# A change to a kernel

A Trainium2 kernel in raw Bass. Each change is traced through the code before it is run; then its result is given, and at the end why.

## The inputs

From the reference program:

~~~python
kernel_name = 'mk_adaln_d2_jaxref_r8_f3b044'
~~~

The reference program's inputs, by name, type and shape:

~~~text
L0_attn_x: float32 [32, 256, 128]
L0_attn_W_qkv: float32 [384, 128]
L0_attn_b_qkv: float32 [384]
L0_attn_W_out: float32 [128, 128]
L0_attn_b_out: float32 [128]
L0_ffn_Wr: float32 [128, 8]
L0_ffn_W1: float32 [8, 128, 512]
L0_ffn_W2: float32 [8, 512, 128]
L0_c: float32 [32, 128]
L0_wmod: float32 [128, 768]
L1_attn_ln_scale: float32 [128]
L1_attn_ln_bias: float32 [128]
L1_attn_wq: float32 [128, 128]
L1_attn_wk: float32 [128, 128]
L1_attn_wv: float32 [128, 128]
L1_ffn_rms_w: float32 [128]
L1_ffn_gate_w: float32 [8, 128]
L1_ffn_W1: float32 [8, 128, 512]
L1_ffn_b1: float32 [8, 512]
L1_ffn_W2: float32 [8, 512, 128]
L1_ffn_b2: float32 [8, 128]
L1_c: float32 [32, 128]
L1_wmod: float32 [128, 768]
~~~

## The kernel

This version passes the check below. Parts that the changes do not touch are left out, as marked.

~~~python
from contextlib import ExitStack
import concourse.bass as bass
from concourse import mybir
F32 = mybir.dt.float32
BF16 = mybir.dt.bfloat16
I32 = mybir.dt.int32
ACT = mybir.ActivationFunctionType
ALU = mybir.AluOpType
AX = mybir.AxisListType
P = 128
B, S, D = 32, 256, 128
NT = S // P
H, HD = 16, 8
HH = H // 2
# ... lines 15 to 22 left out
REGION = B * S + TOK
SLOTS = {0: (2 * B * S + E * (TOK - 1)) // TOK, 1: (B * S + E * (TOK - 1)) // TOK}
SLOTS = {l: n + n % 2 for l, n in SLOTS.items()}
# ... lines 26 to 32 stand in the diff
EPS = 1e-5
EPS_IN = 1e-6
DVE_MARKS = (36, 42)
MIDST = (2, 4, 5, 7, 8, 10, 11, 13, 14)
EXP_SCALE = {0: (1.0, 2.0 ** -0.5), 1: (1.0, 1.0)}
class Signal:
    def __init__(self, handle, per):
        self.handle, self.per = handle, per
    def after(self, b, n=None):
        return 2 * self.per + b * self.per + (self.per if n is None else n)
class Transfers:
    def __init__(self, handles, dmas, begun=1):
        self.handles, self.step, self.begun = handles, 16 * dmas, begun
    def __getitem__(self, u):
        return self.handles[u]
    def start(self, eng):
        for h in self.handles:
            for x in h if isinstance(h, list) else [h]:
                eng.sem_inc(x, self.step * self.begun)
    def of(self, k):
        return self.step * (k + 1 + self.begun)
class Chain:
    def __init__(self, eng, handle):
        self.eng, self.handle, self.base, self.n = eng, handle, 0, 0
        self.meanwhile = None
    def link(self, ins):
        self.mark(ins)
        self.settle()
# ... lines 61 to 63 left out
    def settle(self):
# ... lines 65 to 67 left out
        self.eng.wait_ge(self.handle, self.base + self.n)
# ... lines 69 to 71 left out
    def apart(self):
        self.eng.sem_inc(self.handle, 1)
        self.n += 1
    def loop(self, i, per):
        self.base, self.n, self.entry, self.per = self.n_before + i * per, 0, self.n_before, per
    def before(self):
        self.n_before = self.base + self.n
    def done(self, times):
        assert self.n == self.per, (self.n, self.per)
        self.base, self.n = self.entry + times * self.per, 0
def build(nc, a, out):
    with ExitStack() as ctx:
        def sb(name, shape, dt=F32):
            return ctx.enter_context(nc.sbuf_tensor(name, shape, dt))
        def sem(name):
            return ctx.enter_context(nc.semaphore(name))
# ... lines 88 to 94 left out
        ident_b = sb("ident_b", [P, P], BF16)
        slope_ident = sb("slope_ident", [P, HH, P], BF16)
        dist = sb("dist", [P, 2, P], BF16)
# ... lines 98 to 108 left out
        q_scale = sb("q_scale", [P, 2])
# ... lines 110 to 114 left out
        cT = sb("cT", [P, 2, B])
        silu = sb("silu", [P, 2, B])
        wmod = sb("wmod", [P, 2, 6 * D])
        modT = [sb(f"modT{l}", [P, 6, B]) for l in range(2)]
        gob = sb("gob", [P, B])
        mod_sb = sb("mod_sb", [B, 6 * D])
# ... lines 121 to 124 left out
        X = [sb(f"X{u}", [P, NT, D]) for u in range(2)]
# ... lines 126 to 129 left out
        rs = [sb(f"rs{u}", [P, NT]) for u in range(2)]
        xn = [sb(f"xn{u}", [P, NT, D]) for u in range(2)]
        hT = [sb(f"hT{u}", [P, S]) for u in range(2)]
# ... lines 133 to 142 stand in the diff
        rsum = sb("rsum", [P, NT, 4])
        On = [sb(f"On{u}", [P, NT, H, HD]) for u in range(2)]
        OnT = sb("OnT", [P, S])
# ... lines 146 to 186 left out
        A = [ctx.enter_context(nc.psum_tensor(f"A{n}", [P, NT, S], F32)) for n in range(2)]
        Bp = [ctx.enter_context(nc.psum_tensor(f"B{n}", [P, 2, NT, S], F32)) for n in range(2)]
        M0 = ctx.enter_context(nc.psum_tensor("M0", [P, 512], F32))
        M1 = ctx.enter_context(nc.psum_tensor("M1", [P, 512], F32))
# ... lines 191 to 193 left out
        loads = [
            (ident[:, :], a["ident"]), (ident_b[:, :], a["ident_b"].bitcast(BF16)), (slope_ident[:, :, :], a["slope_ident"].bitcast(BF16)),
            (dist[:, :, :], a["dist"].bitcast(BF16)), (before_tri[:, :], a["before_tri"].bitcast(BF16)), (ones_b[:, :], a["ones_b"].bitcast(BF16)),
            (rev_iota[:, :, :], a["rev_iota"]), (region_row[:, :], a["region_row"]),
            (tile_iota[:, :, :], a["tile_iota"]),
            (token_ids[:, :, :], a["token_ids"]),
            (wq[:, :, :], a["wq"]), (wk[:, :, :], a["wk"]), (wv[:, :, :], a["wv"]), (wo[:, :], a["wo"]),
            (qk_bias[:, :], a["qk_bias"]), (q_scale[:, :], a["q_scale"]), (vo_bias[:, :], a["vo_bias"]),
# ... lines 202 to 219 stand in the diff
                    sp.wait_ge(moded, 8 * (l + 1))
                    sp.dma_start(mod_rows[l], mod_sb[:, :]).then_inc(mod_out, 16)
                    sp.wait_ge(mod_out, 16 * (l + 1))
                sp.wait_ge(stack_loaded, 16 * len(stack_rows))
# ... lines 224 to 228 left out
            def _(pe):
                pe.wait_ge(ready, 1)
                for l in range(2):
                    if l:
                        pe.wait_ge(moded, 8)
                    for j in range(6):
                        pe.matmul(M0[:, j * B:(j + 1) * B], wmod[:, l, j * D:(j + 1) * D], silu[:, l, :],
                                  start=True, stop=True)
                    pe.matmul(A[0][0:B, :, :].rearrange("p t s -> p (t s)"), silu[:, l, :], wmod[:, l, 0:512],
                              start=True, stop=True)
                    pe.matmul(A[1][0:B, 0, :], silu[:, l, :], wmod[:, l, 512:768], start=True, stop=True)\
                        .then_inc(modp, 1)
                pe.matmul(M1[:, 0:1], wo[:, :], vo_bias[:, 0:1], start=True, stop=True).then_inc(modp, 1)
# ... lines 242 to 249 stand in the diff
                ch.n = 2
                for u in range(2):
                    ch.mark(dve.memset(vals[u][:, :, :, HD:HD + 1], 1.0))
# ... lines 253 to 260 left out
                ch.mark(dve.tensor_tensor(qs_bias[:, :], qk_bias[:, 0:1], q_scale[:, 0:1], ALU.mult))
# ... lines 262 to 265 left out
                for l in range(2):
# ... lines 267 to 279 left out
                    for j in (GA, GB):
                        for g, t in ((m[:, j, :], qk[:, 0, 0:B]), (mod_sb[:, j * D:(j + 1) * D], qk[0:B, 1, 0:D])):
# ... lines 282 to 296 left out
            combine(nc, locals())
DEPTH = 3
# ... lines 299 to 320 stand in the diff
        "X XR X1 st mv rs xn hT qk rem parts stack vals mx mneg mrow probs heads rsum On OnT yT "
        "st2 mv2 rs2 xn2 front_rows back_rows xh qs_bias h2 h3 h2T eps_col lg rt r1 sel slot_in token_ids run").split())
    A, Bp, M0, M1, M0b, ident, ident_b, slope_ident, dist = (g[n] for n in
        "A Bp M0 M1 M0b ident ident_b slope_ident dist".split())
    wq, wk, wv, wo, qk_bias, q_scale, modT, gob, gate_w, ln_cols = (g[n] for n in
        "wq wk wv wo qk_bias q_scale modT gob gate_w ln_cols".split())
    before_tri, ones_b, rev_iota, mod_rows, gathered, x_view, region_row = (g[n] for n in
        "before_tri ones_b rev_iota mod_rows gathered x_view region_row".split())
    gb_row, ones_col, lnrow, Y, expert_out, XR, a, w1, w2, b1, b2 = (g[n] for n in
        "gb_row ones_col lnrow Y expert_out XR a w1 w2 b1 b2".split())
    n_choice = CHOICES[l]
    mod = modT[l]
    def sem(name):
        return nc.alloc_semaphore(f"L{l}_{name}")
    def signal(name, per):
        return Signal(sem(name), per)
    def signals(*names, per=1):
        return [signal(n, per) for n in names]
    weights_in, lin_in = sem("weights_in"), sem("lin_in")
    def transfers(name, dmas, begun=1):
        return Transfers([sem(f"{name}{u}") for u in range(2)], dmas, begun)
    x_in = transfers("x_in", 1)
    front_in = transfers("front_in", 4)
# ... lines 344 to 350 stand in the diff
    stats, xn_ready, qk_f32, x1_ready, stats2, xn2_ready, logits_read, slots_ready, pos_read = signals(
        "stats", "xn_ready", "qk_f32", "x1_ready", "stats2", "xn2_ready", "logits_read", "slots_ready", "pos_read")
    sel_ready, w_den = signals("sel_ready", "w_den")
    a_max, o_norm, m_split = signal("a_max", H), signal("o_norm", 4), signal("m_split", 2)
    rsqrt, h_ready, v_ready, onT_read, y_read, rsqrt2, h2T_read, w_exp = signals(
        "rsqrt", "h_ready", "v_ready", "onT_read", "y_read", "rsqrt2", "h2T_read", "w_exp")
    mT_read, b_exp, o_read = signal("mT_read", 2), signal("b_exp", HH), signal("o_read", 4)
    xn_T, qk_proj, v_proj, on_T, y_proj, y_T, h2_T, logits, pos = signals(
        "xn_T", "qk_proj", "v_proj", "on_T", "y_proj", "y_T", "h2_T", "logits", "pos")
    a_scores, m_T, b_scores, pv, o_T = (signal("a_scores", H), signal("m_T", 2), signal("b_scores", HH),
                                        signal("pv", 4), signal("o_T", 4))
    split, h2_ready, scattered = signals("split", "h2_ready", "scattered")
# ... lines 363 to 366 left out
    dve_order, act_order, pool_order = sem("dve_order"), sem("act_order"), sem("pool_order")
    def start(eng, *sigs):
        for s in sigs:
            eng.sem_inc(s.handle, 2 * s.per)
    with nc.Block() as block:
        @block.sync
        def _(sp):
            def rows_of(view, b):
                return view[bass.ds(b, 1)].rearrange("o p t d -> (o p) t d")
            def mod_of(layer, b, first, n):
                return mod_rows[layer][bass.ds(b, 1), first * D:(first + n) * D]\
                    .rearrange("o (j d) -> o j d", j=n).broadcast_to([P, n, D])
            def load_front(b, k, u):
                if l == 0:
                    sp.wait_ge(xn_ready.handle, xn_ready.after(b - 2))
                    sp.dma_start(X[u][:, :, :], rows_of(x_view[0], b)).then_inc(x_in[u], 16)
                else:
                    sp.wait_ge(base_ready.handle, base_ready.after(b - 2))
                    sp.dma_start(X[u][:, :, :], rows_of(x_view[1], b)).then_inc(x_in[u], 16)
# ... lines 386 to 389 left out
            def load_back(b, k, u):
                sp.wait_ge(h2_ready.handle, h2_ready.after(b - 2))
                if l == 1:
                    sp.wait_ge(base_out[u], base_out.of(k))
                sp.dma_start(XR[u][:, :, :], rows_of(x_view[2 * l], b)).then_inc(back_in[u], 16)
                sp.dma_start(back_rows[u][:, :, :], mod_of(l, b, GA, 3)).then_inc(back_in[u], 16)
# ... lines 396 to 430 stand in the diff
                    load_front(*at(3))
# ... lines 432 to 438 stand in the diff
                    store_base(*at(1))
# ... lines 440 to 446 stand in the diff
            sp.wait_ge(weights_in, 16 * len(weights))
            for u in range(2):
                sp.wait_ge(x1_out[u], x1_out.of(B // 2 - 1))
                if l == 1:
                    sp.wait_ge(base_out[u], base_out.of(B // 2 - 1))
        @block.gpsimd
        def _(pool):
            start(pool, split, h2_ready, scattered, *([base_ready, x2_ready] if l else []))
            ch = Chain(pool, pool_order)
            def split_qk(b, k, u):
                pool.wait_ge(qk_f32.handle, qk_f32.after(b))
                for half in range(2):
                    pool.wait_ge(stack_in[u][half], stack_in.of(k - 1))
                p = parts[u]
# ... lines 461 to 464 left out
                pool.tensor_tensor(p[:, :, 2, :], rem[:, :, :], p[:, :, 1, :], ALU.subtract).then_inc(split.handle, 1)
            def add_experts(b, k, u):
                pool.wait_ge(x_in[u], x_in.of(k))
                pool.wait_ge(front_in[u], front_in.of(k))
# ... lines 469 to 471 left out
                pool.tensor_tensor(X[u][:, :, :], X[u][:, :, :], y[:, 0, :, :], ALU.add).then_inc(x2_ready.handle, 1)
            def residual_base(b, k, u):
# ... lines 474 to 476 left out
                pool.wait_ge(base_out[u], base_out.of(k - 1))
# ... lines 478 to 481 left out
                pool.tensor_tensor(h, h, X[u][:, :, :], ALU.add).then_inc(base_ready.handle, 1)
            def modulate(b, k, u):
                pool.wait_ge(xn2_ready.handle, xn2_ready.after(b))
                pool.wait_ge(back_in[u], back_in.of(k))
# ... lines 486 to 496 left out
                        pool.indirect_dma_start(gathered[l], bass.IndirectOffsetOnAxis(ap=slot_in[u][:, c, t:t + 1], axis=0),
                                                (h3 if l else h2)[u][:, t, :], None).then_inc(scat_out[u], 16)
# ... lines 499 to 505 stand in the diff
                    residual_base(*at(1))
                if l and at(-2):
                    modulate(*at(-2))
                if at(-2) and l == 0:
                    modulate(*at(-2))
                if at(-3):
                    scatter(*at(-3))
                if l and at(3):
                    add_experts(*at(3))
                if at(-3):
                    scatter_done(*at(-3))
            run_ticks(pool, tick, ch, 10 if l else 5)
        @block.scalar
        def _(act):
            start(act, rsqrt, h_ready, v_ready, onT_read, y_read, rsqrt2, h2T_read, w_exp, mT_read, b_exp, o_read, qk_f32)
# ... lines 521 to 536 left out
            def first_h(b, k, u):
                act.wait_ge(xn_T.handle, xn_T.after(b))
                act.wait_ge(v_proj.handle, v_proj.after(b - 2))
                act.activation(hT[u][:, :], M0[:, 0:S], ACT.Identity,
                               bias=ln_cols[:, 1:2] if l else mod[:, SA, bass.ds(b, 1)],
                               scale=ln_cols[:, 0:1] if l else mod[:, CA, bass.ds(b, 1)]).then_inc(h_ready.handle, 1)
            def read_qk(b, k, u):
                act.wait_ge(qk_proj.handle, qk_proj.after(b))
                act.wait_ge(split.handle, split.after(b - 1))
# ... lines 546 to 553 left out
                ins.then_inc(qk_f32.handle, 1)
            def values(b, k, u):
                act.wait_ge(v_proj.handle, v_proj.after(b))
                act.wait_ge(pv.handle, pv.after(b - 2))
                act.activation(vals[u][:, :, :, 0:HD],
                               M0[:, 0:NT * D].rearrange("p (t h d) -> p t h d", t=NT, h=H), ACT.Copy)\
                    .then_inc(v_ready.handle, 1)
            def max_rows(b, k, u, half):
                act.wait_ge(m_T.handle, m_T.after(b, half + 1))
                act.wait_ge(m_in[1 - u][half], m_in.of(k - 1 + u))
                act.activation(mrow[half][:, :], M0b[0:2 * HH, 2 * S:3 * S], ACT.Copy).then_inc(mT_read.handle, 1)
            def exps(b, k, u, c):
                act.wait_ge(b_scores.handle, b_scores.after(b, c + 1))
                g4 = c // 2
                act.wait_ge(pv.handle, pv.after(b, g4 - 1) if g4 >= 2 else pv.after(b - 1, g4 + 3))
                act.activation(probs[c % 4][:, :, :, :], Bp[c % 2][:, :, :, :], ACT.Exp,
                               scale=EXP_SCALE[l][c // 4]).then_inc(b_exp.handle, 1)
# ... lines 571 to 581 left out
            def second_h(b, k, u):
                act.wait_ge(h2_T.handle, h2_T.after(b))
                if l:
                    act.activation(h2T[:, :], M0[:, 0:S], ACT.Identity, scale=ln_cols[:, 2:3]).then_inc(h2T_read.handle, 1)
                else:
                    act.activation(h2T[:, :], M0[:, 0:S], ACT.Copy).then_inc(h2T_read.handle, 1)
            def weights(b, k, u):
                act.wait_ge(w_den.handle, w_den.after(b))
                if l:
# ... lines 591 to 597 stand in the diff
                def layer(n, step, off):
                    if l == n and at(off):
                        step(*at(off))
                def step(f, off, *args):
# ... lines 602 to 607 stand in the diff
                chunk(1)
# ... lines 609 to 615 stand in the diff
                layer(1, second_rsqrt, -2)
                layer(0, read_on, -2)
                chunk(4)
                layer(0, read_y, -2)
                step(head_sums, -1, 1)
                chunk(5)
                step(weights, -3)
                layer(0, second_rsqrt, -2)
                chunk(6)
                layer(1, inner_rsqrt, 2)
                layer(1, rms_rsqrt_of, -2)
                step(head_sums, -1, 2)
                step(max_rows, 0, 0)
                chunk(7)
                step(first_h, 2)
            run_ticks(act, tick, ch, 5 if l else 3)
        @block.vector
        def _(dve):
            start(dve, stats, xn_ready, x1_ready, stats2, xn2_ready, logits_read, slots_ready, pos_read,
# ... lines 635 to 661 left out
            def first_stats(b, k, u):
                dve.wait_ge(x_in[u], x_in.of(k))
# ... lines 664 to 668 left out
            def added_stats(b, k, u):
                dve.wait_ge(x2_ready.handle, x2_ready.after(b))
                moments(X[u], st, mv[u], stats)
            def outer_norm(b, k, u):
# ... lines 673 to 675 left out
                normed(X[u], mv[u], rs[u], xn[u], h_rows)
# ... lines 677 to 686 left out
                normed(xn[u], mv[u], rs[u], xn[u], xn_ready)
            def row_max(b, k, u, h):
# ... lines 689 to 701 stand in the diff
                if g == 0:
                    if l:
# ... lines 704 to 708 left out
                ch.link(dve.reciprocal(rsum[:, :, :], o[:, :, :, HD]))
                dst = On[u][:, :, 4 * g:4 * g + 4, :] if l == 0 else \
                    On[u][:, :, :, :].rearrange("p t (h f) d -> p t f h d", f=2)[:, :, g // 2, 4 * (g % 2):4 * (g % 2) + 4, :]
                dve.tensor_tensor(dst, o[:, :, :, 0:HD],
                                  rsum[:, :, :].unsqueeze(3).broadcast_to([P, NT, 4, HD]), ALU.mult)\
                    .then_inc(o_norm.handle, 1)
            def residual(b, k, u):
                dve.wait_ge(back_in[u], back_in.of(k))
                dve.wait_ge(x1_out[u], x1_out.of(k - 1))
# ... lines 718 to 754 left out
            def read_logits(b, k, u):
                dve.wait_ge(logits.handle, logits.after(b))
                dve.tensor_copy(lg[:, :, :], M0[:, LG:LG + NT * E].rearrange("p (t e) -> p t e", t=NT))\
                    .then_inc(logits_read.handle, 1)
            def choose_first(b, k, u):
# ... lines 760 to 763 left out
                dve.wait_ge(logits_read.handle, logits_read.after(b))
# ... lines 765 to 777 left out
            def weigh_choices(b, k, u):
                row = (h3 if l else h2)[u]
                dve.wait_ge(w_exp.handle, w_exp.after(b))
                if l:
                    ch.link(dve.tensor_reduce(r1[:, 6, :], rt[:, 4, :, :], AX.X, ALU.add))
# ... lines 783 to 787 left out
            def place(b, k, u):
# ... lines 789 to 796 left out
                for c in range(n_choice):
                    ch.mark(dve.tensor_reduce(r1[:, 8 + c, :], rt[:, 6 + c, :, :], AX.X, ALU.add))
# ... lines 799 to 805 stand in the diff
                        taken.append(h)
                        row_max(*at(0), h)
                def maxima(first, n):
                    for h in range(first, first + n):
                        maximum(h)
                    ch.meanwhile = (lambda: maximum(first + n)) if l == 1 and first + n in MIDST else None
                def layer(n, step, off):
                    if l == n and at(off):
                        step(*at(off))
                def step(f, off, *args):
                    if at(off):
                        f(*at(off), *args)
                step(split_max, -1, 1)
                maxima(0, 1)
                step(normalise, -2, 2)
# ... lines 821 to 859 left out
            run_ticks(dve, tick, ch, DVE_MARKS[l])
        @block.tensor
        def _(pe):
            start(pe, xn_T, qk_proj, v_proj, on_T, y_proj, y_T, h2_T, logits, pos, a_scores, m_T, b_scores, pv, o_T)
# ... lines 864 to 872 left out
            def project_qk(b, k, u):
                pe.wait_ge(h_ready.handle, h_ready.after(b))
                pe.matmul(M0[:, 0:S], wq[:, l, :], hT[u][:, :], start=True, stop=True)
                pe.matmul(M0[:, S:2 * S], wk[:, l, :], hT[u][:, :], start=True, stop=True).then_inc(qk_proj.handle, 1)
            def project_v(b, k, u):
                for t in range(NT):
# ... lines 879 to 915 stand in the diff
                pe.wait_ge(b_exp.handle, b_exp.after(b, 2 * g + 2))
                pe.wait_ge(o_norm.handle, o_norm.after(b, g) if g else o_norm.after(b - 1))
# ... lines 918 to 931 left out
            def gate(b, k, u):
                pe.wait_ge(h2T_read.handle, h2T_read.after(b))
# ... lines 934 to 937 left out
            def count(b, k, u):
                pe.wait_ge(sel_ready.handle, sel_ready.after(b))
                pe.matmul(M0[:, PS:PS + E], before_tri[:, :], sel[:, 0, :], start=True, stop=True)
                pe.matmul(M0[:, PS + E:PS + 2 * E], before_tri[:, :], sel[:, 1, :], start=True, stop=False)
                pe.matmul(M0[:, PS + E:PS + 2 * E], ones_b[:, :], sel[:, 0, :], start=False, stop=True)
# ... lines 943 to 1022 stand in the diff
                heads_step(turn_heads, -1, 2)
            run_ticks(pe, tick)
def experts(nc, l, g):
    (ident, ones_row, a, region_row, tile_iota, run, run_i, cnt_i, n_tiles, tile_base, reached, tile_tab,
     tile_e, tile_row, tile_rev, first_choice, row_weight, row_dest, w1, w2, b1, b2, w1s, w2s, b2s, row_end, xt, xtT, hid, yt, A, Bp,
     M0, M1, ln_cols, gathered, expert_out) = (g[n] for n in (
        "ident ones_row a region_row tile_iota run run_i cnt_i n_tiles tile_base reached tile_tab "
        "tile_e tile_row tile_rev first_choice row_weight row_dest w1 w2 b1 b2 w1s w2s b2s row_end xt xtT hid yt A Bp "
        "M0 M1 ln_cols gathered expert_out").split())
    slots = SLOTS[l]
    pairs = slots // 2
    def sem(name):
        return nc.alloc_semaphore(f"L{l}_{name}")
    def signals(*names):
        return [Signal(sem(n), 1) for n in names]
    run_ready, table_ready = sem("run_ready"), sem("table_ready")
    zeroed = sem("slack_zeroed")
    xt_in = Transfers([sem(f"xt_in{u}") for u in range(2)], 1)
    yt_out = Transfers([sem(f"yt_out{u}") for u in range(2)], NT, 0)
    xt_T, xtT_ready, w1_staged, w2_staged, end_read, routed, first, hidden, second, y_done, scattered = signals(
        "xt_T", "xtT_ready", "w1_staged", "w2_staged", "end_read", "routed", "first_products", "hidden", "second_products", "y_done", "y_scattered")
    dve_order, pool_order = sem("tiles_dve_order"), sem("tiles_pool_order")
    def tile(k, n):
        return k * 2 + n, k + n // 2, n % 2
    with nc.Block() as block:
# ... lines 1048 to 1069 left out
        def _(pool):
# ... lines 1071 to 1078 left out
            def scatter_done(s, k, u):
                pool.wait_ge(yt_out[u], yt_out.of(k))
# ... lines 1081 to 1087 left out
        def _(dve):
# ... lines 1089 to 1115 left out
            def stage_w1(s, k, u):
                e = dve.value_load(tile_e[0:1, bass.ds(s, 1)], min_val=0, max_val=E - 1)
                dve.wait_ge(first.handle, first.after(s - 2))
# ... lines 1119 to 1128 left out
            def read_end(s, k, u):
                dve.wait_ge(xt_in[u], xt_in.of(k))
# ... lines 1131 to 1170 left out
            def pair(k, more):
                if more:
                    e = [stage_w1(*tile(k, 2))]
                route(*tile(k, 0))
                if more:
                    e.append(stage_w1(*tile(k, 3)))
                route(*tile(k, 1))
                read_y(*tile(k, 0))
                if more:
                    ahead(k, 2, e[0])
                read_y(*tile(k, 1))
                if more:
                    ahead(k, 3, e[1])
# ... lines 1184 to 1193 left out
        def _(act):
# ... lines 1195 to 1197 left out
            def activate(s, k, u):
                act.wait_ge(first.handle, first.after(s))
                act.wait_ge(second.handle, second.after(s - 2))
                src = Bp[u][:, :, :, :].rearrange("p j t s -> p (j t) s")
                if l == 0:
                    act.activation(hid[u][:, :, :], src, ACT.Relu).then_inc(hidden.handle, 1)
# ... lines 1204 to 1213 left out
        def _(pe):
# ... lines 1215 to 1217 left out
            def turn_x(s, k, u):
                pe.wait_ge(xt_in[u], xt_in.of(k))
# ... lines 1220 to 1223 left out
            def to_hidden(s, k, u):
# ... lines 1225 to 1230 left out
                ins.then_inc(first.handle, 1)
# ... lines 1232 to 1244 left out
            def pair(k, more):
                to_hidden(*tile(k, 0))
                to_hidden(*tile(k, 1))
                if more:
                    turn_x(*tile(k, 2))
                from_hidden(*tile(k, 0))
                if more:
                    turn_x(*tile(k, 3))
                from_hidden(*tile(k, 1))
# ... lines 1254 to 1258 left out
def combine(nc, g):
# ... lines 1260 to 1263 left out
    rows = "(g q p) d -> g p q d"
# ... lines 1265 to 1275 left out
    def sem(name):
        return nc.alloc_semaphore(f"out_{name}")
    x_in = Transfers([sem(f"x_in{u}") for u in range(2)], 3)
    stored = Transfers([sem(f"stored{u}") for u in range(2)], 1)
    summed = Signal(sem("summed"), 1)
    dve_order = sem("dve_order")
    with nc.Block() as block:
# ... lines 1283 to 1296 left out
        def _(act):
# ... lines 1298 to 1304 left out
            for u in range(2):
                act.wait_ge(stored[u], stored.of(groups // 2 - 1))
        @block.vector
        def _(dve):
# ... lines 1309 to 1311 left out
            with dve.Fori(0, groups // 2) as k:
                ch.loop(k, 2)
                for u in range(2):
                    dve.wait_ge(x_in[u], x_in.of(k))
                    dve.wait_ge(stored[u], stored.of(k - 1))
# ... lines 1317 to 1319 left out
                assert ch.n == ch.per
def inputs_of(x):
    import numpy as np
    def bits(x):
# ... lines 1324 to 1331 stand in the diff
    slope = 2.0 ** -np.arange(HH)
    pos = np.arange(S)
    rows = np.zeros((4, H, 2, S))
    sign = np.where(pos < P, 1.0, -1.0)
    rows[0, :, 0] = np.tile(slope, 2)[:, None] * (sign * pos)[None]
    rows[1, :, 0] = -np.tile(slope, 2)[:, None] * sign[None]
# ... lines 1338 to 1345 stand in the diff
    pads[:, TOKEN] = B * S + np.arange(PADS * TOK)
    pads[:, REV] = -1.0
    return {
        "x": n["L0_attn_x"],
        "ident": np.eye(P, dtype=f), "ident_b": bits(np.eye(P)),
        "slope_ident": bits(np.eye(P)[:, None, :] * slope[None, :, None]),
        "dist": bits(np.stack([-2.0 * np.maximum(r - c, 0), -2.0 * np.maximum(c - r, 0)], 1)),
        "before_tri": bits(r < c), "ones_b": bits(np.ones((P, P))),
        "rev_iota": np.broadcast_to(E - np.arange(E, dtype=f), (P, 2, E)).copy(),
        "region_row": np.broadcast_to(np.arange(E, dtype=f) * REGION, (P, E)).copy(),
        "tile_iota": np.broadcast_to(np.arange(slots, dtype=f)[None, :, None], (P, slots, E + 1)).copy(),
        "token_ids": (np.arange(P)[:, None, None] + S * np.arange(B)[None, :, None]
                      + P * np.arange(NT)[None, None, :]).astype(f),
        "pads": pads, "stack_rows0": bits(rows), "stack_rows1": bits(rows1),
        "wq": np.stack([wqkv[0:D].T[:, stacked], n["L1_attn_wq"][:, stacked]], 1),
        "wk": np.stack([wqkv[D:2 * D].T[:, stacked], n["L1_attn_wk"][:, stacked]], 1),
# ... lines 1362 to 1368 stand in the diff
        "gate_w": np.stack([n["L0_ffn_Wr"], n["L1_ffn_gate_w"].T], 1),
        "cT": np.stack([n["L0_c"].T, n["L1_c"].T], 1),
        "wmod0": n["L0_wmod"], "wmod1": n["L1_wmod"],
        "w1_0": n["L0_ffn_W1"].transpose(1, 0, 2), "w1_1": n["L1_ffn_W1"].transpose(1, 0, 2),
        "w2_0": n["L0_ffn_W2"].reshape(E, FC, P, D).transpose(2, 0, 1, 3),
        "w2_1": n["L1_ffn_W2"].reshape(E, FC, P, D).transpose(2, 0, 1, 3),
        "b1": n["L1_ffn_b1"].reshape(E, FC, P).transpose(2, 0, 1),
        "b2": n["L1_ffn_b2"][None],
    }
def kernel(**inputs):
    import numpy as np
# ... lines 1380 to 1382 left out
    arrays = {f"in_{k}": np.ascontiguousarray(v) for k, v in inputs_of(inputs).items()}
    aps = {k[3:]: nc.dram_tensor(k, v.shape, mybir.dt.from_np(v.dtype), kind="ExternalInput").ap()
           for k, v in arrays.items()}
    out = nc.dram_tensor("out_0", (B, S, D), F32, kind="ExternalOutput").ap()
    build(nc, aps, out)
    return launch(nc, [arrays], core_ids=[0]).results[0]["out_0"]
~~~

## The check

Each version is built for the chip and then run in the instruction-level simulator with its race detector on. The run must end, and the outputs must be finite and agree with the reference within bounds. A version can fail by a data race, a semaphore race, a deadlock, NaN or inf, wrong values, a read of memory that it has not written, or a refusal by the build. The simulator fills memory that was never written with NaN and refuses most reads of bytes that still belong to an earlier tile.

## Change 1, to the kernel above

~~~diff
--- before.py
+++ after.py
@@ -26,7 +26,10 @@
 CHOICES = {0: 2, 1: 1}
 PRODUCTS = [(0, 0), (0, 1), (0, 2), (1, 0), (1, 1), (2, 0)]
 LIN = HD * len(PRODUCTS)
-MROW = P - 2
+MROW = LIN + 2
+ROWS = MROW + 2
+HALF = P // 2
+STACKS = 4
 SA, CA, GA, SB, CB, GB = range(6)
 BIG = 3.0e38
 LG, PS = S + P, S + P + NT * E
@@ -133,10 +136,10 @@
         qk = sb("qk", [P, 2, S])
         rem = sb("rem", [P, 2, S])
         parts = [sb(f"parts{u}", [P, 2, 3, S], BF16) for u in range(2)]
-        stack = [sb(f"stack{u}", [P, H, 2, S], BF16) for u in range(2)]
+        stack = [sb(f"stack{v}", [P, HH, 2, S], BF16) for v in range(STACKS)]
         vals = [sb(f"vals{u}", [P, NT, H, VW]) for u in range(2)]
-        mx = [sb(f"mx{u}", [P, H, NT]) for u in range(2)]
-        mneg = sb("mneg", [P, 2, NT, 2, HH], BF16)
+        mx = [sb(f"mx{u}", [P, 2, NT, 2, HH // 2]) for u in range(2)]
+        mneg = sb("mneg", [P, 2, NT, 2, 2, HH // 2], BF16)
         mrow = [sb(f"mrow{u}", [2 * HH, S], BF16) for u in range(2)]
         probs = [sb(f"probs{n}", [P, 2, NT, S]) for n in range(4)]
         heads = [sb(f"heads{n}", [P, S]) for n in range(2)]
@@ -202,18 +205,17 @@
             (ln_cols[:, :], a["ln_cols"]), (lnrow[:, :, :], a["ln_rows"].broadcast_to([P, 2, D])), (gate_w[:, :, :], a["gate_w"]), (cT[:, :, :], a["cT"]),
             (wmod[:, 0, :], a["wmod0"]), (wmod[:, 1, :], a["wmod1"]),
         ]
-        stack_rows = [(stack[u][first:first + 2, :, :, :], a["stack_rows0"][n:n + 2].bitcast(BF16))
-                      for u in range(2) for n, first in ((0, LIN), (2, MROW))]
+        stack_rows = [(stack[v][HALF * j + LIN:HALF * j + ROWS, :, :, :], a["stack_rows0"][j].bitcast(BF16))
+                      for v in range(STACKS) for j in range(2)]
         loaded, ready, modp, moded, mod_out = (sem(n) for n in
             ("setup_loaded", "setup_ready", "setup_products", "setup_modulation", "mod_rows_written"))
-        stack_zero, stack_loaded = sem("setup_stack_zeroed"), sem("setup_stack_loaded")
+        stack_loaded = sem("setup_stack_loaded")
         set_act, set_dve = sem("setup_act_order"), sem("setup_dve_order")
         with nc.Block() as block:
             @block.sync
             def _(sp):
                 for dst, src in loads:
                     sp.dma_start(dst, src).then_inc(loaded, 16)
-                sp.wait_ge(stack_zero, 2)
                 for dst, src in stack_rows:
                     sp.dma_start(dst, src).then_inc(stack_loaded, 16)
                 for l in range(2):
@@ -242,8 +244,6 @@
             @block.vector
             def _(dve):
                 ch = Chain(dve, set_dve)
-                for u in range(2):
-                    dve.memset(stack[u][:, :, :, :], 0.0).then_inc(stack_zero, 1)
                 for u in range(2):
                     dve.memset(vals[u][:, :, :, :], 0.0).then_inc(set_dve, 1)
                 dve.wait_ge(set_dve, 2)
@@ -299,22 +299,24 @@
 def run_ticks(eng, tick, ch=None, per=0):
     def peeled(i):
         return lambda off: (i + off, (i + off) // 2, (i + off) % 2) if 0 <= i + off < B else None
+    def slot(i):
+        return lambda off: (i + off) % STACKS
     for i in range(-DEPTH, DEPTH):
-        tick(peeled(i))
-    pairs = (B - 2 * DEPTH) // 2
+        tick(peeled(i), slot(i))
+    rounds = (B - 2 * DEPTH) // STACKS
     if ch:
         ch.before()
-    with eng.Fori(0, pairs) as k:
+    with eng.Fori(0, rounds) as k:
         if ch:
-            ch.loop(k, 2 * per)
-        for i in (DEPTH, DEPTH + 1):
-            tick(lambda off: (k * 2 + (i + off), k + (i + off) // 2, (i + off) % 2))
+            ch.loop(k, STACKS * per)
+        for i in range(DEPTH, DEPTH + STACKS):
+            tick(lambda off: (k * STACKS + (i + off), k * (STACKS // 2) + (i + off) // 2, (i + off) % 2), slot(i))
         if ch:
-            assert ch.n == 2 * per, ch.n
+            assert ch.n == STACKS * per, ch.n
     if ch:
-        ch.done(pairs)
-    for i in range(DEPTH + 2 * pairs, B + DEPTH):
-        tick(peeled(i))
+        ch.done(rounds)
+    for i in range(DEPTH + STACKS * rounds, B + DEPTH):
+        tick(peeled(i), slot(i))
 def attention(nc, l, g):
     (X, XR, X1, st, mv, rs, xn, hT, qk, rem, parts, stack, vals, mx, mneg, mrow, probs, heads, rsum, On, OnT, yT,
      st2, mv2, rs2, xn2, front_rows, back_rows, xh, qs_bias, h2, h3, h2T, eps_col, lg, rt, r1, sel, slot_in, token_ids, run) = (g[n] for n in (
@@ -344,7 +346,7 @@
     back_in = transfers("back_in", 2)
     base_out = transfers("base_out", 1)
     stack_in = Transfers([[sem(f"stack_in{u}{h}") for h in range(2)] for u in range(2)], len(PRODUCTS))
-    m_in = Transfers([[sem(f"m_in{u}{h}") for h in range(2)] for u in range(2)], 1)
+    m_in = Transfers([[sem(f"m_in{u}{h}") for h in range(2)] for u in range(2)], 2)
     x1_out = transfers("x1_out", 1)
     scat_out = transfers("rows_out", NT * n_choice, 0)
     y_view = expert_out[0][0:2 * B * S, :].rearrange("(c b t p) d -> c b p t d", c=2, b=B, p=P)
@@ -396,35 +398,39 @@
             def store_base(b, k, u):
                 sp.wait_ge(base_ready.handle, base_ready.after(b))
                 sp.dma_start(rows_of(x_view[2], b), xh[u][:, :, :]).then_inc(base_out[u], 16)
-            def stack_up(b, k, u, half):
-                if half == 0:
-                    sp.wait_ge(split.handle, split.after(b))
-                sp.wait_ge(b_scores.handle, b_scores.after(b - 2, 4 * half + 4))
-                for r, (pq, pk) in enumerate(PRODUCTS):
-                    src = parts[u][:, :, :, :].rearrange("p q r s -> p (q r) s")
-                    sp.dma_start(stack[u][HD * r:HD * r + HD, HH * half:HH * half + HH, :, :],
-                                 src[64 * half:64 * half + 64, pq:4 + pk:3 + pk - pq, :])\
-                        .then_inc(stack_in[u][half], 16)
-            def stack_max(b, k, u, half):
+            def stack_up(b, k, u, v):
+                sp.wait_ge(split.handle, split.after(b))
+                if not isinstance(b, int) or b >= STACKS:
+                    sp.wait_ge(b_scores.handle, b_scores.after(b - STACKS, HH))
+                for j in range(2):
+                    for r, (pq, pk) in enumerate(PRODUCTS):
+                        src = parts[u][:, :, :, :].rearrange("p q r s -> p (q r) s")
+                        first = HALF * j + HD * r
+                        sp.dma_start(stack[v][first:first + HD, :, :, :],
+                                     src[HALF * j:HALF * j + HALF, pq:4 + pk:3 + pk - pq, :])\
+                            .then_inc(stack_in[u][j], 16)
+            def stack_max(b, k, u, v, half):
                 sp.wait_ge(mT_read.handle, mT_read.after(b, half + 1))
-                sp.dma_start(stack[u][MROW:MROW + 2, HH * half:HH * half + HH, 0, :], mrow[half][:, :])\
-                    .then_inc(m_in[u][half], 16)
+                for j in range(2):
+                    first = HALF * j + MROW
+                    sp.dma_start(stack[v][first:first + 2, 4 * half:4 * half + 4, 0, :], mrow[half][8 * j:8 * j + 8, :])\
+                        .then_inc(m_in[u][half], 16)
             def store_x1(b, k, u):
                 sp.wait_ge(x1_ready.handle, x1_ready.after(b))
                 sp.dma_start(rows_of(x_view[1 + 2 * l], b), X1[u][:, :, :]).then_inc(x1_out[u], 16)
             weights = [(w1[:, :, :], a[f"w1_{l}"]), (w2[:, :, :, :], a[f"w2_{l}"])]
             if l == 1:
                 weights += [(b1[:, :, :], a["b1"]), (b2[:, :, :], a["b2"])]
-                for u in range(2):
-                    sp.dma_start(stack[u][LIN:LIN + 2, :, :, :], a["stack_rows1"][0:2].bitcast(BF16)).then_inc(lin_in, 16)
-                sp.wait_ge(lin_in, 32)
+                for v in range(STACKS):
+                    for j in range(2):
+                        sp.dma_start(stack[v][HALF * j + LIN:HALF * j + MROW, :, :, :],
+                                     a["stack_rows1"][j, 0:2].bitcast(BF16)).then_inc(lin_in, 16)
+                sp.wait_ge(lin_in, 16 * 2 * STACKS)
             for t in (x_in, stack_in, m_in, x1_out, front_in, back_in, base_out):
                 t.start(sp)
-            def tick(at):
-                if at(0):
-                    stack_up(*at(0), 1)
+            def tick(at, slot):
                 if at(-1):
-                    stack_max(*at(-1), 1)
+                    stack_max(*at(-1), slot(-1), 1)
                 if at(-1):
                     load_back(*at(-1))
                 if at(3) and l == 0:
@@ -432,7 +438,7 @@
                 if at(-2) and l:
                     store_x1(*at(-2))
                 if at(1):
-                    stack_up(*at(1), 0)
+                    stack_up(*at(1), slot(1))
                 if at(-2) and l == 0:
                     store_x1(*at(-2))
                 if l and at(1):
@@ -440,7 +446,7 @@
                 if l and at(3):
                     load_front(*at(3))
                 if at(0):
-                    stack_max(*at(0), 0)
+                    stack_max(*at(0), slot(0), 0)
             for dst, src in weights:
                 sp.dma_start(dst, src).then_inc(weights_in, 16)
             run_ticks(sp, tick)
@@ -499,7 +505,7 @@
             def scatter_done(b, k, u):
                 pool.wait_ge(scat_out[u], scat_out.of(k))
                 pool.sem_inc(scattered.handle, 1)
-            def tick(at):
+            def tick(at, slot):
                 if at(1):
                     split_qk(*at(1))
                 if l and at(1):
@@ -591,7 +597,7 @@
                     act.activation(rt[:, 4, :, :], rt[:, 3, :, :], ACT.Exp).then_inc(w_exp.handle, 1)
                 else:
                     act.activation(r1[:, 5, :], r1[:, 4, :], ACT.Exp).then_inc(w_exp.handle, 1)
-            def tick(at):
+            def tick(at, slot):
                 def chunk(c):
                     if at(-1):
                         exps(*at(-1), c)
@@ -602,6 +608,7 @@
                     if at(off):
                         f(*at(off), *args)
                 chunk(0)
+                step(max_rows, -1, 1)
                 step(head_sums, -2, 3)
                 step(second_h, -3)
                 layer(0, first_rsqrt, 2)
@@ -609,7 +616,6 @@
                 step(read_qk, 1)
                 chunk(2)
                 layer(1, first_rsqrt, 2)
-                step(max_rows, -1, 1)
                 step(head_sums, -1, 0)
                 chunk(3)
                 step(values, 0)
@@ -689,13 +695,15 @@
                 dve.wait_ge(a_scores.handle, a_scores.after(b, h + 1))
                 if h == 0:
                     dve.wait_ge(m_split.handle, m_split.after(b - 2))
-                dve.tensor_reduce(mx[u][:, h, :], A[h % 2][:, :, :], AX.X, ALU.max).then_inc(a_max.handle, 1)
+                dve.tensor_reduce(mx[u][:, h // HH, :, h % 2, h % HH // 2], A[h % 2][:, :, :], AX.X, ALU.max)\
+                    .then_inc(a_max.handle, 1)
             def split_max(b, k, u, half):
                 dve.wait_ge(a_max.handle, a_max.after(b, HH * (half + 1)))
                 dve.wait_ge(m_T.handle, m_T.after(b - 1, half + 1))
-                v = mx[u][:, HH * half:HH * half + HH, :].rearrange("p h t -> p t h")
-                ch.link(dve.tensor_scalar(mneg[:, half, :, 0, :], v, -1.0, None, ALU.mult))
-                dve.scalar_tensor_tensor(out=mneg[:, half, :, 1, :], in0=v, scalar=-1.0, in1=mneg[:, half, :, 0, :],
+                v = mx[u][:, half, :, :, :].rearrange("p t j i -> p (t j) i")
+                hi, lo = (mneg[:, half, :, :, n, :].rearrange("p t j i -> p (t j) i") for n in range(2))
+                ch.link(dve.tensor_scalar(hi, v, -1.0, None, ALU.mult))
+                dve.scalar_tensor_tensor(out=lo, in0=v, scalar=-1.0, in1=hi,
                                          op0=ALU.mult, op1=ALU.subtract).then_inc(m_split.handle, 1)
             def normalise(b, k, u, g):
                 dve.wait_ge(o_T.handle, o_T.after(b, g + 1))
@@ -799,7 +807,7 @@
                 ch.settle()
                 dve.wait_ge(pos_read.handle, pos_read.after(b))
                 dve.tensor_copy(slot_in[u][:, 0:n_choice, :], r1[:, 8:8 + n_choice, :]).then_inc(slots_ready.handle, 1)
-            def tick(at):
+            def tick(at, slot):
                 taken = []
                 def maximum(h):
                     if at(0) and h not in taken:
@@ -879,37 +887,46 @@
                     ins = pe.matmul(M0[:, t * P:(t + 1) * P], hT[u][:, t * P:(t + 1) * P], wv[:, l, :],
                                     start=True, stop=True)
                 ins.then_inc(v_proj.handle, 1)
-            def scores_a(b, k, u, h):
-                if h % HH == 0:
-                    pe.wait_ge(stack_in[u][h // HH], stack_in.of(k))
-                pe.wait_ge(a_max.handle, a_max.after(b, h - 1) if h >= 2 else a_max.after(b - 1, H + h - 1))
-                n = MROW
-                for t in range(NT):
-                    ins = pe.matmul(A[h % 2][:, t, :], stack[u][0:n, h, 0, t * P:(t + 1) * P],
-                                    stack[u][0:n, h, 1, :], start=True, stop=(l == 1))
-                    if l == 0:
-                        ins = pe.matmul(A[h % 2][:, t, t * P:(t + 1) * P], slope_ident[:, h % HH, :],
-                                        dist[:, t, :], start=False, stop=True)
-                ins.then_inc(a_scores.handle, 1)
+            def scores(at, slot, n):
+                c, j = n // 2, n % 2
+                if at(0):
+                    b, k, u = at(0)
+                    if n < 2:
+                        pe.wait_ge(stack_in[u][j], stack_in.of(k))
+                    pe.wait_ge(a_max.handle, a_max.after(b, n - 1) if n >= 2 else a_max.after(b - 1, H + n - 1))
+                if at(-1) and j == 0:
+                    b, k, u = at(-1)
+                    if c % 4 == 0:
+                        pe.wait_ge(m_in[u][c // 4], m_in.of(k))
+                    pe.wait_ge(b_exp.handle, b_exp.after(b, c - 1) if c >= 2 else b_exp.after(b - 1, HH + c - 1))
+                for t in range(NT):
+                    if at(0):
+                        rows = stack[slot(0)][HALF * j:HALF * j + MROW, c, :, :]
+                        last_a = pe.matmul(A[j][:, t, :], rows[:, 0, t * P:(t + 1) * P], rows[:, 1, :],
+                                           start=(t == 0), stop=(l == 1), skip_group_check=True)
+                    if at(-1):
+                        rows = stack[slot(-1)][HALF * (1 - j):HALF * (1 - j) + ROWS, c, :, :]
+                        last_b = pe.matmul(Bp[c % 2][:, 1 - j, t, :], rows[:, 1, t * P:(t + 1) * P], rows[:, 0, :],
+                                           start=(t == 0), stop=(l == 1), skip_group_check=True)
+                if l == 0:
+                    for t in range(NT):
+                        if at(0):
+                            last_a = pe.matmul(A[j][:, t, t * P:(t + 1) * P], slope_ident[:, n % HH, :],
+                                               dist[:, t, :], start=False, stop=True, skip_group_check=True)
+                    for t in range(NT):
+                        if at(-1):
+                            last_b = pe.matmul(Bp[c % 2][:, 1 - j, t, t * P:(t + 1) * P], slope_ident[:, (n + 1 - 2 * j) % HH, :],
+                                               dist[:, 1 - t, :], start=False, stop=True, skip_group_check=True)
+                if at(0):
+                    last_a.then_inc(a_scores.handle, 1)
+                if at(-1) and j == 1:
+                    last_b.then_inc(b_scores.handle, 1)
             def turn_max(b, k, u, half):
                 pe.wait_ge(m_split.handle, m_split.after(b, half + 1))
                 for t in range(NT):
                     ins = pe.transpose(M0b[0:2 * HH, 2 * S + t * P:2 * S + (t + 1) * P],
-                                       mneg[:, half, t, :, :].rearrange("p c h -> p (c h)"), ident_b[:, :])
+                                       mneg[:, half, t, :, :, :].rearrange("p j n i -> p (j n i)"), ident_b[:, :])
                 ins.then_inc(m_T.handle, 1)
-            def scores_b(b, k, u, c):
-                if c % 4 == 0:
-                    pe.wait_ge(m_in[u][c // 4], m_in.of(k))
-                pe.wait_ge(b_exp.handle, b_exp.after(b, c - 1) if c >= 2 else b_exp.after(b - 1, HH + c - 1))
-                for j in range(2):
-                    h = 2 * c + j
-                    for t in range(NT):
-                        ins = pe.matmul(Bp[c % 2][:, j, t, :], stack[u][:, h, 1, t * P:(t + 1) * P],
-                                        stack[u][:, h, 0, :], start=True, stop=(l == 1))
-                        if l == 0:
-                            ins = pe.matmul(Bp[c % 2][:, j, t, t * P:(t + 1) * P], slope_ident[:, h % HH, :],
-                                            dist[:, 1 - t, :], start=False, stop=True)
-                ins.then_inc(b_scores.handle, 1)
             def weigh(b, k, u, g):
                 if g == 0:
                     pe.wait_ge(v_ready.handle, v_ready.after(b))
@@ -943,80 +960,71 @@
                 pe.matmul(M0[:, PS + 2 * E:PS + 3 * E], ones_b[:, :], sel[:, 0, :], start=True, stop=False)
                 pe.matmul(M0[:, PS + 2 * E:PS + 3 * E], ones_b[:, :], sel[:, 1, :], start=False, stop=True)\
                     .then_inc(pos.handle, 1)
-            def tick(at):
-                def a_pass(*hs):
-                    if at(0):
-                        for h in hs:
-                            scores_a(*at(0), h)
+            def tick(at, slot):
+                def pair(n):
+                    if at(0) or at(-1):
+                        scores(at, slot, n)
                 def m0_read(*uses):
                     for sig, off, *n in uses:
                         if at(off):
                             pe.wait_ge(sig.handle, sig.after(at(off)[0], *n))
                             return
-                def chunk(c):
-                    if at(-1):
-                        scores_b(*at(-1), c)
                 def heads_step(step, off, g):
                     if at(off):
                         step(*at(off), g)
-                a_pass(0, 1)
-                chunk(0)
-                a_pass(2)
+                pair(0)
+                pair(1)
+                if at(-1):
+                    m0_read((mT_read, -1, 1))
+                    turn_max(*at(-1), 1)
+                pair(2)
                 heads_step(weigh, -2, 3)
                 if at(-3):
                     m0_read((h_ready, 1), (mT_read, -1, 1), (mT_read, -2, 2))
                     turn_h2(*at(-3))
-                a_pass(3)
-                chunk(1)
+                pair(3)
                 if at(1):
+                    m0_read((mT_read, -1, 2))
                     m0_read((h2T_read, -3))
                     project_qk(*at(1))
-                a_pass(4)
+                pair(4)
                 heads_step(turn_heads, -2, 3)
-                a_pass(5)
+                pair(5)
                 if at(-3):
                     m0_read((qk_f32, 1))
                     gate(*at(-3))
-                chunk(2)
-                a_pass(6)
-                if at(-1):
-                    m0_read((logits_read, -3), (qk_f32, 1))
-                    turn_max(*at(-1), 1)
+                pair(6)
                 heads_step(weigh, -1, 0)
-                a_pass(7)
-                chunk(3)
+                pair(7)
                 if at(0):
                     m0_read((mT_read, -1, 2), (qk_f32, 1))
+                    m0_read((qk_f32, 1))
                     project_v(*at(0))
-                a_pass(8)
+                pair(8)
                 heads_step(turn_heads, -1, 0)
                 if at(-2) and l == 0:
                     m0_read((v_ready, 0), (mT_read, -1, 2), (logits_read, -3))
                     turn([On[at(-2)[2]][:, t, :, :].rearrange("p h d -> p (h d)") for t in range(NT)], o_norm, at(-2)[0], on_T)
-                a_pass(9)
-                chunk(4)
+                pair(9)
                 if at(-2) and l == 0:
                     project_out(*at(-2))
-                a_pass(10)
+                pair(10)
                 heads_step(weigh, -1, 1)
                 if at(-2) and l == 0:
                     turn([yT[:, t * P:(t + 1) * P] for t in range(NT)], y_read, at(-2)[0], y_T)
-                a_pass(11)
-                chunk(5)
-                a_pass(12)
+                pair(11)
+                pair(12)
                 heads_step(turn_heads, -1, 1)
                 if at(-3):
                     m0_read(*[(x1_ready, -2)] * (l == 0), (v_ready, 0), (mT_read, -1, 2))
                     count(*at(-3))
-                a_pass(13)
-                chunk(6)
-                a_pass(14)
+                pair(13)
+                pair(14)
                 heads_step(weigh, -1, 2)
-                a_pass(15)
+                pair(15)
                 if at(0):
                     m0_read((pos_read, -3), *[(x1_ready, -2)] * (l == 0), (v_ready, 0))
                     turn_max(*at(0), 0)
-                chunk(7)
                 if at(2):
                     m0_read((mT_read, 0, 1), (qk_f32, 1))
                     turn(by_tile(xn[at(2)[2]]), xn_ready, at(2)[0], xn_T)
@@ -1324,8 +1332,9 @@
         return (np.ascontiguousarray(x, np.float32).view(np.uint32) >> 16).astype(np.uint16)
     n = {k: np.asarray(v) for k, v in x.items()}
     r, c = np.arange(P)[:, None], np.arange(P)[None, :]
-    half, d, h8 = np.meshgrid(np.arange(2), np.arange(HD), np.arange(HH), indexing="ij")
-    stacked = (16 * h8 + 8 * half + d).reshape(-1)
+    j, d, half, i4 = np.meshgrid(np.arange(2), np.arange(HD), np.arange(2), np.arange(HH // 2), indexing="ij")
+    stacked = (16 * (2 * i4 + j) + 8 * half + d).reshape(-1)
+    in_first = (half == 0).reshape(-1)
     half, h8, d = np.meshgrid(np.arange(2), np.arange(HH), np.arange(HD), indexing="ij")
     by_head = (16 * h8 + 8 * half + d).reshape(-1)
     wqkv, bqkv = n["L0_attn_W_qkv"], n["L0_attn_b_qkv"]
@@ -1338,8 +1347,9 @@
     rows[0, :, 1] = 1.0
     rows[1, :, 1] = pos
     rows[2:, :, 1] = 1.0
+    rows = rows.reshape(4, HH, 2, 2, S).transpose(2, 0, 1, 3, 4)
     rows1 = rows.copy()
-    rows1[:2, :, 0] = 0.0
+    rows1[:, :2, :, 0] = 0.0
     f = np.float32
     slots = SLOTS[0]
     pads = np.zeros((PADS * TOK, W), f)
@@ -1362,7 +1372,7 @@
         "wv": np.stack([wqkv[2 * D:].T[:, by_head], n["L1_attn_wv"][:, by_head]], 1),
         "wo": n["L0_attn_W_out"].T[by_head],
         "qk_bias": np.stack([bqkv[0:D][stacked], bqkv[D:2 * D][stacked]], 1),
-        "q_scale": np.stack([np.where(np.arange(D) < 64, HD ** -0.5, (2.0 / HD) ** 0.5), np.full(D, D ** -0.5)], 1).astype(f),
+        "q_scale": np.stack([np.where(in_first, HD ** -0.5, (2.0 / HD) ** 0.5), np.full(D, D ** -0.5)], 1).astype(f),
         "vo_bias": np.stack([bqkv[2 * D:][by_head], n["L0_attn_b_out"]], 1),
         "ln_cols": np.stack([n["L1_attn_ln_scale"], n["L1_attn_ln_bias"], n["L1_ffn_rms_w"]], 1),
         "ln_rows": np.stack([n["L1_attn_ln_scale"], n["L1_attn_ln_bias"]])[None],
~~~

### Trace

1. Inventory of the diff, in order.
 - Constants: MROW = 48 + 2 = 50, ROWS = 52, HALF = 64, STACKS = 4.
 - Buffers: `stack` becomes four [P, 8, 2, S] bf16 tiles. `mx` and `mneg` gain a parity axis j.
 - Setup: the stack zeroing and `stack_zero` go, and `stack_rows` is split by j.
 - `run_ticks`: rounds of four ticks, with a `slot` argument.
 - `m_in` counts 2 DMAs. `stack_up` moves to one call at offset 1, and `stack_max` issues two DMAs. `lin_in` target is 16·2·4.
 - ACT: `max_rows(-1, 1)` moves up to just after `chunk(0)`.
 - DVE: `row_max` and `split_max` use the new layout.
 - PE: `scores_a` and `scores_b` merge into `scores` (banks A[j], Bp[c%2][:, 1-j]). `turn_max(-1, 1)` moves from after the seventh A head to after `pair(1)`. The M0 guards change.
 - Host: `stacked`, `in_first`, `rows` and `rows1` are reordered.

2. Space and unwritten rows. The old stack took 16·2·256·2 = 16 KiB twice; the new one takes 8 KiB four times, so the total is equal. With zeroing gone, are unwritten rows read? A reads 64j..64j+49 and B reads 64j..64j+51. `stack_up` writes 0..47 of each half, and `stack_rows` writes 48..51. Rows 52..63 are never read.

3. Head layout. Partition order is (j, d, half, i), and the value 16(2i+j)+8half+d belongs to head 8half+2i+j. The destination puts it at c = 4half+i in half j, and head 2c+j is the same number. `in_first` follows the same order. `rows.reshape(4, HH, 2, 2, S).transpose(2, 0, 1, 3, 4)` gives (j, row, c, q/k, s), four rows for LIN:ROWS. For the maxima, `mneg` flattens to 8j+4n+i; `mrow[half][8 * j:8 * j + 8, :]` fills rows n and columns i of `4 * half:4 * half + 4`. These agree.

4. Ticks. rounds = 26 // 4 = 6. Peeled ticks run -3..2, the loop covers 3..26, and the tail covers 27..34. At k = 5, i = 6, off = 0: b = 26, u = 0, slot 2 = 26 % 4. The chain assert scales to 4·per. Consistent.

5. Does stack reuse lose a wait? `stack_up` for b = 4 waits `b_scores.after(0, 8)`, which is met after pair 15 of image 0's B pass. PE's A reads of image 0 came a tick earlier in program order, and the Trainium skill states on its TensorE page that matmuls complete in program order. For b < 4 the wait is skipped and the slot has no earlier user in the layer. Can two groups share `stack_in[u][j]` in flight? `split_qk` waits `stack_in.of(k - 1)` for both halves before `split`, so b-2 has landed. For `m_in`, 32 per image matches two DMAs, and `max_rows` waits the previous image's `m_in`.

6. PSUM groups in `scores`. A[j] is 2·256·4 = 2 KiB, one bank. `start=(t == 0)` clears its bits; t = 1 finds them clear and overwrites; the slope products then accumulate on both. Each Bp[c%2][:, 1-j] is a bank of its own too. In pair 0 row tile 0 writes A[0] and row tile 64 writes Bp[0][:, 1], so concurrent row tiles hit different banks. The B slope index is (0+1)%8 = 1 for pair 0 and (1+1-2)%8 = 0 for pair 1, which is right. The Bp guard at j = 0 covers both banks of the chunk: for c = 2 it waits one exp, number 0.

7. Deadlock question for the early `turn_max(-1, 1)`. It needs `m_split.after(b, 2)`, and DVE's `split_max(-1, 1)` opens the tick with maxima from the previous one. ACT's `chunk(0)` needs `b_scores` from pair 1, then `max_rows` needs `m_T`. SP's `stack_max` for half 1 opens its tick, and PE first needs it at pair 8. No cycle.

8. M0 ordering. M0 is 512 fp32, one bank. M0b columns 512..767 in bf16 are its fp32 columns 256..383, taking M0b as the bf16 view of M0; its line is left out, but `by_tile(xn...)` waiting on `(mT_read, 0, 1)` treats the two as one bank. Who last used M0 before the moved `turn_max`? The previous tick ends with `turn(by_tile(xn[at(2)[2]]), ...)` into M0[:, 0:S], and ACT's last step there is `step(first_h, 2)`, reading `M0[:, 0:S]` and incrementing `h_ready`.

9. Is that read finished when `turn_max(-1, 1)` writes the bank? Its guard is `m0_read((mT_read, -1, 1))`, plus `m_split` inside. Take tick 1: `turn_max` is for image 0, and the `first_h` in question was issued at tick 0 for image 2.
 - `mT_read.after(0, 1)` comes from `max_rows(0, 0)` at tick 0, before `chunk(7)` and `first_h` in ACT's order.
 - `m_split.after(0, 2)` comes from DVE's `split_max`, which waits `a_max` and `m_T`, neither fed by `first_h`.
 - Pairs 0 and 1 wait `stack_in` of image 1, `a_max`, `m_in` of image 0, and `b_exp.after(b - 1, 7)`, at most the seventh exp of the tick before.
 None passes through `h_ready` of image 2. Before the change `turn_h2` or `project_qk` waited on `h_ready` before `turn_max` was reached; both now come after it.

10. Could a middle trip order it? At tick 10, pair 0 waits seven exps of image 8, ending with chunk 6 of tick 9. `first_h` for image 11 stands after chunk 7 on ACT. Even pair 2's wait for eight exps comes later than `turn_max` and still excludes `first_h`. So PE writes bank M0 while ACT may read it, on the same quadrants. The skill's PSUM page says a TensorE write and a ScalarE read of one bank and quadrant collide even at disjoint columns.

11. A second place: `turn_h2(-3)` after pair 2 has `m0_read((h_ready, 1), (mT_read, -1, 1), (mT_read, -2, 2))`, which takes the first available entry only: h_ready of the previous tick. ACT's `max_rows(-1, 1)` of this tick reads M0b after `chunk(0)`. `weigh(-2, 3)` waits `b_exp` and `o_norm` of the older image, so nothing printed waits `mT_read.after(b, 2)` before `turn_h2` writes M0. The first such wait is the one before `project_qk`, which is too late. The body of `turn` is left out; its call passes `xn_ready`-type operand signals only.

12. Are bank conflicts at disjoint columns something this code respects? `project_v` writes columns 0..255 yet waits `mT_read`, whose reader is at 256..383, and `turn(by_tile(xn...))` does likewise. So guarding is by bank, and these two gaps stand out.

13. Weighing. Layout, counts, slots and reuse hold. The unordered M0 accesses are met first in layer 0 at tick 1 (`turn_max` against `first_h`), then at tick 3 (`turn_h2` against `max_rows`). Values would probably be right, as the columns differ, but the race detector is expected to report the bank conflict.

Verdict before the run: it fails with a data race (chance of passing: 10 in 100).

### Result

The version failed with a data race.

~~~text
PsumBankConflict: PSUM bank conflict (core 0): PE WRITE(M0) and the earlier Activation READ(M0) both use PSUM bank 6, partitions 0-31, and nothing orders them: the earlier instruction is Activation instruction #16 and engine PE is only synchronized with Activation instructions through #15.
Prior Instruction I-1233 : ACT Activation wait:S[L0_v_proj]>=3 out=[dt.float32@hT0_set:[[256, 128], [1, 256]]] in=[dt.float32@M0_set:[[512, 128], [1, 256]], dt.float32@modT0_set+2:[[192, 128], [1, 1]], dt.float32@modT0_set+34:[[192, 128], [1, 1]], 0] func=ActivationFunctionType.Identity  update:S[L0_h_ready]++1
Current Instruction I-4715 :  PE Matmult wait:S[L0_m_split]>=6 out=[dt.bfloat16@M0_set+512:[[1024, 16], [1, 128]]] in=[dt.bfloat16@ident_b_set:[[128, 128], [1, 128]], dt.bfloat16@mneg_set+32:[[64, 128], [1, 16]]] start_tensor_calc=True stop_tensor_calc=True is_transpose=True tile_size=(128, 32) tile_position=(0, 0) 
~~~

## Trying a fix

Steps 9 and 11 found both gaps. v_proj>=3 is first_h of image 2; m_split>=6 is turn_max of image 0, half 1, against ACT #16. The moved turn_max no longer carries logits_read to project_v, nor to the tail turn of On; those need it too.

~~~diff
--- before.py
+++ after.py
@@ -976,10 +976,10 @@
                 pair(1)
                 if at(-1):
-                    m0_read((mT_read, -1, 1))
+                    m0_read((h_ready, 1), (mT_read, -1, 1))
                     turn_max(*at(-1), 1)
                 pair(2)
                 heads_step(weigh, -2, 3)
                 if at(-3):
-                    m0_read((h_ready, 1), (mT_read, -1, 1), (mT_read, -2, 2))
+                    m0_read((mT_read, -1, 2), (mT_read, -2, 2))
                     turn_h2(*at(-3))
                 pair(3)
@@ -1000,9 +1000,10 @@
                     m0_read((mT_read, -1, 2), (qk_f32, 1))
                     m0_read((qk_f32, 1))
+                    m0_read((logits_read, -3))
                     project_v(*at(0))
                 pair(8)
                 heads_step(turn_heads, -1, 0)
                 if at(-2) and l == 0:
-                    m0_read((v_ready, 0), (mT_read, -1, 2), (logits_read, -3))
+                    m0_read((v_ready, 0), (logits_read, -3), (mT_read, -1, 2))
                     turn([On[at(-2)[2]][:, t, :, :].rearrange("p h d -> p (h d)") for t in range(NT)], o_norm, at(-2)[0], on_T)
                 pair(9)
~~~

turn_max now follows first_h, turn_h2 follows max_rows, and project_v follows the logits read. No count changes. The early max_rows needs only chunk 0 and m_T, both issued before turn_h2, so no cycle appears; logits_read was formerly awaited even earlier. The main risk is a second fault in the new row-tile writes, stack reuse or a left-out DVE order, which the first stop at tick 1 could have hidden. Chance of passing: 77 in 100.

The patched version passed the check.

The run confirms that the message is gone and no deadlock arose; the patched version was not run on a chip. The added wait removes the reported fault: `turn_max` now waits for `first_h`. `turn_h2` likewise waits for `max_rows`. No run tested the `turn_h2` and `logits_read` hunks alone. The forecast's "needs only chunk 0 and m_T" is false: `max_rows` also waits `m_in[1 - u][half]`, for the previous image.

## Why change 1 failed

The skill's PSUM page gives the rule: two engines must not access one bank and quadrant unordered, even at disjoint columns. Before the change, `project_qk(*at(1))` stood ahead of `turn_max`, and its `h_ready.after(b)` wait covered the read. If the two overlapped on a chip, the page says a collision is raised and the reader mostly gets wrong data (not run).

The trace in hindsight. Steps 8 to 10 decided it. Step 8's reliance on the left-out M0b line is settled: the message shows `M0_set+512` with a bf16 pitch of 1024.

Step 13 is false as to a chip: "Values would probably be right, as the columns differ". The PSUM page says colliding reads mostly return wrong data even at disjoint columns.

Step 11's gap (`turn_h2` against `max_rows(-1, 1)`) is likely real, but no run showed it, and it leans on the left-out body of `turn`. The patched version puts `(mT_read, -1, 2)` first there. ACT issues that read after the previous tick's `first_h`, so the wait covers both.

Step 12 counts two gaps and overlooks `logits_read`: `turn_max` had waited for it after `gate`, and `project_v` had relied on that through `mT_read`. With `turn_max` ahead of `gate`, the printed guard of `project_v` no longer covers that DVE read. Whether another wait ordered it rests on left-out lines.

To carry over. When a PSUM write is moved on TensorE, list for each other engine its last earlier access to that bank and quadrant, in that engine's issue order. Check that some wait ahead of the write, direct or through other waits, covers that access and not only one issued before it. A first-match guard list such as `m0_read` waits for one entry only: that entry, with the waits already made, must cover every listed access, or a second wait is needed. Check too which later writes had relied on the moved write's old guard.
